# A change to a kernel

A Trainium2 kernel in raw Bass. Each change is traced through the code before it is run; then its result is given, and at the end why.

## The inputs

From the reference program:

~~~python
kernel_name = 'mk_flamingo_gated_d1_seqx_r8_ae8b08'
~~~

The reference program's inputs, by name, type and shape:

~~~text
x: float32 [128, 64, 128]
ctx_1024: float32 [128, 64, 128]
mask_BxS2_ik0: int32 [128, 64]
g_xattn: float32 [1]
g_ffn: float32 [1]
L0_xattn_WQ: float32 [128, 128]
L0_xattn_WK: float32 [128, 128]
L0_xattn_WV: float32 [128, 128]
L0_xattn_WO: float32 [128, 128]
L0_ffn_gate_w: float32 [8, 128]
L0_ffn_gate_b: float32 [8]
L0_ffn_w1: float32 [8, 128, 128]
L0_ffn_b1: float32 [8, 128]
L0_ffn_w3: float32 [8, 128, 128]
L0_ffn_b3: float32 [8, 128]
L0_ffn_w2: float32 [8, 128, 128]
L0_ffn_b2: float32 [8, 128]
L0_ffn_ws1: float32 [256, 128]
L0_ffn_bs1: float32 [256]
L0_ffn_ws3: float32 [256, 128]
L0_ffn_bs3: float32 [256]
L0_ffn_ws2: float32 [128, 256]
L0_ffn_bs2: float32 [128]
~~~

## The kernel

This version passes the check below. Parts that the changes do not touch are left out, as marked.

~~~python
import concourse.bass as bass
from concourse import mybir
from contextlib import ExitStack
BATCH, SEQ, DIM, HEADS = 128, 64, 128, 16
DK = DIM // HEADS
EXPERTS, INTER, TOPK, SHARED = 8, 128, 2, 256
TOKENS = BATCH * SEQ
TILE = 128
TILES = TOKENS // TILE
UT = 2
UNITS = TILES // UT
UTOK = UT * TILE
GT = 2 * UT
GROUPS = TILES // GT
NEG = -1.0e30
# ... lines 16 to 22 stand in the diff
SPARE = EXPERTS * REGION
ETILES = (TOPK * TOKENS // ETILE + EXPERTS - 1 + 1) // 2 * 2
SPARES = ETILES - TOPK * TOKENS // ETILE
PADS = EXPERTS + SPARES
WROW = 3 * INTER + 2 + DIM
# ... lines 28 to 30 left out
class At:
    def __init__(self, it, k):
        self.n = it * 2 + k
        self.half = it + k // 2
        self.par = k % 2
        self.known = isinstance(it, int)
    def exists(self):
        return (not self.known) or 0 <= self.n < UNITS
    def later_than(self, m):
        return (not self.known) or self.n >= m
class Links:
    def __init__(self, engine, sem):
        self.engine, self.sem, self.count, self.base = engine, sem, 0, 0
    def done(self, ins):
        ins.then_inc(self.sem, 1)
        self.count += 1
    def wait(self, apart=False):
        if apart:
            wait_apart(self.engine, (self.sem, self.base + self.count))
        else:
            self.engine.wait_ge(self.sem, self.base + self.count)
def wait_apart(engine, *waits):
    for s, v in waits:
        engine.wait_ge(s, v)
    engine.nop(nofuse=True)
def spread(ap, axis, n):
    wide = ap.unsqueeze(axis)
    shape = list(wide.shape)
    shape[axis] = n
    return wide.broadcast_to(shape)
def build_program(nc, x, inputs_t, mask, attention_w, shared_w, experts, consts, dest_rows, pad_rows, out):
    f32, bf16, i32, u32 = mybir.dt.float32, mybir.dt.bfloat16, mybir.dt.int32, mybir.dt.uint32
    ALU, ACT, AX = mybir.AluOpType, mybir.ActivationFunctionType, mybir.AxisListType
# ... lines 64 to 66 left out
    routed = nc.dram_tensor("routed_rows", [SPARE + SPARES * ETILE, ROW], f32, kind="Internal").ap()
    results = nc.dram_tensor("expert_results", [TOPK * TOKENS + PADS * ETILE, DIM], f32, kind="Internal").ap()
    ctx = ExitStack()
    with ctx:
# ... lines 71 to 74 left out
        X = sb("X", [128, TILES, DIM])
        X2T = sb("X2T", [128, TOKENS])
        CST = sb("CST", [128, consts.shape[1]])
        DEST = sb("DEST", [128, TOPK, TILES], i32)
        at = {}
        pos = 0
# ... lines 81 to 88 stand in the diff
        ONES = sb("ONES", [128, 128], bf16)
        TG = sb("TG", [128, 2])
        NM = sb("NM", [128, TILES])
        CARRY = sb("CARRY", [128, GT + 1, EXPERTS], bf16)
        AW = sb("AW", [128, attention_w.shape[1]])
        WQ_IN, WK, WV, WO = (AW[:, i * DIM:(i + 1) * DIM] for i in range(4))
        GW, GB = AW[:, 4 * DIM:4 * DIM + EXPERTS], AW[:, 4 * DIM + EXPERTS:4 * DIM + 2 * EXPERTS]
# ... lines 96 to 102 left out
        MI = sb("MI", [TILES, TILE], i32)
        MF = sb("MF", [TILES, TILE])
        loaded, shared_in, mask_float, mask_turned, setup = (sem(n) for n in (
            "loaded", "shared_in", "mask_float", "mask_turned", "setup"))
        BANKS = ctx.enter_context(nc.psum_tensor("BANKS", [128, 8, 512], f32))
        PS = [BANKS[:, i, :] for i in range(8)]
        with ExitStack() as own:
            def sa(name, shape, dt=f32):
                return own.enter_context(nc.sbuf_tensor(name, shape, dt))
            ST1, ST2 = sa("ST1", [128, UT, 6]), sa("ST2", [128, UT, 6])
            MV1, MV2 = sa("MV1", [128, UT, 2]), sa("MV2", [128, UT, 2])
            RS1, RS2, VE1, VE2 = (sa(n, [128, UT]) for n in ("RS1", "RS2", "VE1", "VE2"))
            RQ = sa("RQ", [128, 2, UT])
            HALFNEG, EPSV = sa("HALFNEG", [128, UT]), sa("EPSV", [128, UT])
            XCT = sa("XCT", [128, 2, 2, UTOK])
            QT = sa("QT", [128, 2 * UT, SEQ])
# ... lines 119 to 128 stand in the diff
            LG = sa("LG", [128, GT, EXPERTS])
            M8 = sa("M8", [128, GT, 8])
            I8 = sa("I8", [128, GT, 8], u32)
            IF = sa("IF", [128, GT, TOPK])
            OH = sa("OH", [128, GT, TOPK, EXPERTS])
            OHS = sa("OHS", [128, GT, EXPERTS], bf16)
            NL = sa("NL", [128, GT, EXPERTS + TOPK])
            EX = sa("EX", [128, GT, EXPERTS + TOPK])
            Z, RZ = sa("Z", [128, GT]), sa("RZ", [128, GT])
            RB = sa("RB", [128, GT, EXPERTS])
            OP = sa("OP", [128, GT, TOPK, EXPERTS])
# ... lines 140 to 167 stand in the diff
            HT = sa("HT", [128, 2, 2, ETILE])
            YB = sa("YB", [128, 2, 2, DIM])
            YW = sa("YW", [128, 2, 2, 2, DIM])
            SGS = sa("SGS", [128, 2, UTOK])
            HS = sa("HS", [128, 2, 2, UTOK])
            ZB = sa("ZB", [128, UT, DIM])
            TX, H, SH, ZP, YP = PS[0], PS[1:3], PS[3:5], PS[5], PS[6:8]
# ... lines 175 to 184 left out
            TRIPS = (UNITS - 6) // 2
# ... lines 186 to 244 left out
            def _(sp):
                def load_x(u):
                    sp.dma_start(X[:, tiles_of(u), :], x_tiles[:, tiles_of(u), :]).then_inc(x_in[u.par], 16)
                def load_t(u):
                    sp.dma_start(XCT[:, u.par, :, :], inputs_t[:, bass.ds(u.n * 2 * UTOK, 2 * UTOK)]).then_inc(t_in[u.par], 16)
# ... lines 250 to 255 left out
                def step(it, k):
                    e, f, i, u, w, v, y = around(it, k)
                    f2 = At(it, k + 3)
                    if f2.exists() and f2.later_than(2):
                        sp.wait_ge(x_in[f.par], 16 * (f.half + 1))
                        load_x(f2)
                        sp.wait_ge(v_ready, f.n + 1)
                        load_t(f2)
                    if v.exists() and v.par:
                        sp.wait_ge(x2t_out, v.n + 1)
                        sp.dma_start(X2T[:, bass.ds(v.half * (GT * TILE), GT * TILE)], X2G[:, :]).then_inc(x2t_saved, 16)
# ... lines 267 to 274 left out
                sp.wait_ge(scattered, 16 * TOPK * GT * GROUPS)
                def expert_step(it, j):
# ... lines 277 to 284 left out
                    for p in range(2):
                        row, expert = places[2 * p], nc.s_assert_within(
                            places[2 * p + 1], 0, EXPERTS - 1, skip_runtime_bounds_check_because=WITHIN)
                        sp.dma_start(XB[:, b, p, :, :], routed[bass.ds(row, ETILE), :].rearrange("(a p) c -> p a c", p=128)).then_inc(tiles_in[b], 16)
                        sp.dma_start(WB[:, b, p, :], experts[bass.ds(expert * 128, 128), :]).then_inc(tiles_in[b], 16)
                run_b(sp, expert_step)
            @block.tensor
            def _(pe):
                pe.wait_ge(loaded, 64)
# ... lines 294 to 300 stand in the diff
                        nc.tensor.matmul(S[g][:, :], IB[:, :], spread(spread(TRI[:, :], 1, HG), 1, UT), start=True, stop=False,
                                         skip_group_check=True)
                    for t in range(UT):
                        for g in pair:
                            for b in range(2):
                                rows = slice(32 * g, 32 * g + 32)
                                last = nc.tensor.matmul(
                                    S[g][SEQ * b:SEQ * b + SEQ, t * HG * SEQ:(t + 1) * HG * SEQ], QT[rows, 2 * t + b, :],
                                    KB[rows, 2 * t + b, :, :], start=False, stop=(t == 1), tile_position=(32 * g, SEQ * b),
# ... lines 310 to 331 stand in the diff
                    if i.exists():
                        pe.wait_ge(qk_out, 2 * (i.n + 1))
# ... lines 334 to 347 stand in the diff
                        for t in range(UT):
                            last = nc.tensor.transpose(T[0][:, UTOK + t * TILE:UTOK + (t + 1) * TILE], X2[:, v.par * UT + t, :], ident)
                        last.then_inc(x2t_ready, 1)
                    if i.exists():
# ... lines 352 to 374 stand in the diff
                        last.then_inc(wo_ready, 1)
                    if u.exists():
                        if v.exists():
                            pe.wait_ge(x2t_out, v.n + 1)
                        if i.exists() and not w.exists():
                            pe.wait_ge(v_out, 4 * (i.n + 1))
                        pe.wait_ge(exp_done, u.n * 2 + 1)
                        turn_p(u, 0)
                        turn_p(u, 1)
                    if f.exists():
                        pe.wait_ge(t_in[f.par], 16 * (f.half + 1))
                        if f.later_than(1):
                            pe.wait_ge(qk_out, 2 * f.n)
                        nc.tensor.matmul(M1[:, 0:UTOK], WQ[:, :], XCT[:, f.par, 0, :], start=True, stop=True)
# ... lines 389 to 410 stand in the diff
                    cols = X2T[:, bass.ds(unit * UTOK, UTOK)]
                    for c in range(2):
                        nc.tensor.matmul(banks[0][:, c * UTOK:(c + 1) * UTOK], WS1[:, c * 128:c * 128 + 128], cols, start=True, stop=True)
                    for c in range(2):
                        last = nc.tensor.matmul(banks[1][:, c * UTOK:(c + 1) * UTOK], WS3[:, c * 128:c * 128 + 128], cols,
                                                start=True, stop=True)
                    last.then_inc(sh_ready, 1)
                def outer(par):
                    for t in range(UT):
                        for c in range(2):
                            last = nc.tensor.matmul(ZP[:, t * DIM:(t + 1) * DIM], HS[:, par, c, t * TILE:(t + 1) * TILE],
                                                    WS2[:, c, :], start=(c == 0), stop=(c == 1))
                    last.then_inc(z_ready, 1)
# ... lines 424 to 436 left out
                def expert_step(it, j):
                    n = SLOTS * it + j
                    if is_step(it, j):
# ... lines 440 to 442 left out
                        for p in range(2):
                            cols = XTB[:, j % 2, p * ETILE:(p + 1) * ETILE]
# ... lines 445 to 451 left out
                    if is_step(it, j + 1):
# ... lines 453 to 456 left out
                        for p in range(2):
                            for a in range(2):
                                last = nc.tensor.transpose(TX[:, p * ETILE + a * 128:p * ETILE + a * 128 + 128],
                                                           XB[:, b, p, a, 0:DIM], ident)
                        last.then_inc(tx_ready, 1)
                    if later(it, j, 1):
                        for p in range(2):
# ... lines 464 to 466 left out
                            for a in range(2):
                                last = nc.tensor.matmul(YP[p][:, a * DIM:(a + 1) * DIM], HT[:, (j - 1) % 2, p, a * 128:a * 128 + 128],
                                                        WB[:, (j - 1) % SLOTS, p, 256:384], start=True, stop=True)
                            last.then_inc(y_ready, 1)
# ... lines 471 to 477 left out
            def _(act):
# ... lines 479 to 481 left out
                act.wait_ge(loaded, 64)
                nc.scalar.activation(TG[:, :], GATES, ACT.Tanh).then_inc(setup, 1)
                act.wait_ge(setup, 8)
                def copy(dst, src):
# ... lines 486 to 492 stand in the diff
                    for t in range(UT):
                        p = P[:, i.par, 2 * c:2 * c + 2, t * HG * SEQ:(t + 1) * HG * SEQ]
                        ins = nc.scalar.activation(p, p, ACT.Exp, scale=RQ[:, i.par, t:t + 1])
                    ins.then_inc(exp_done, 1)
                def masked_k(heads):
                    for h in heads:
                        ins = nc.scalar.activation(KB[:, :, h, :], M1[:, UTOK:2 * UTOK].rearrange("p (s k) -> p s k", k=SEQ),
                                                   ACT.Copy, scale=hmask[:, h:h + 1])
                    ins.then_inc(qk_out, 1)
                def step(it, k):
                    e, f, i, u, w, v, y = around(it, k)
# ... lines 504 to 514 stand in the diff
                            act.wait_ge(x2t_saved, 16 * v.half)
                        copy(X2G[:, v.par * UTOK:(v.par + 1) * UTOK], T[0][:, UTOK:2 * UTOK]).then_inc(x2t_out, 1)
                    if i.exists():
                        soften(i, 0)
                    if u.exists():
                        p_out(u, 0)
                        p_out(u, 1)
                    if f.exists():
                        act.wait_ge(qk_ready, f.n + 1)
                        copy(QT[:, :, :], M1[:, 0:UTOK])
# ... lines 525 to 529 left out
                        p_out(u, 3)
                    if f.exists():
                        masked_k((2, 3))
                        act.wait_ge(v_ready, f.n + 1)
                        if u.exists():
# ... lines 535 to 542 stand in the diff
                        if v.later_than(2) and not last_group(v):
                            act.wait_ge(scattered, 16 * TOPK * GT * v.half)
                        copy(stage_of(v)[:, :, :, 0:DIM], spread(X2[:, :, :], 1, TOPK)).then_inc(stage_x, 1)
                    if i.exists():
                        soften(i, 1)
                run(act, step)
                def gate(banks, m):
                    act.wait_ge(sh_ready, m + 1)
                    for c in range(2):
                        nc.scalar.activation(SGS[:, c, :], banks[0][:, c * UTOK:(c + 1) * UTOK], ACT.Silu,
# ... lines 553 to 559 left out
                def expert_step(it, j):
# ... lines 561 to 567 left out
                    if later(it, j, 1):
# ... lines 569 to 571 left out
                        for p in range(2):
                            act.wait_ge(yb_done, 2 * n - 1 + p)
                            for a in range(2):
                                nc.scalar.activation(YW[:, (j - 1) % 2, p, a, :], YB[:, p, a, :], ACT.Copy,
                                                     scale=XB[:, (j - 1) % SLOTS, p, a, DIM:DIM + 1]).then_inc(yw_done, 1)
                run_b(act, expert_step)
            @block.vector
# ... lines 579 to 594 stand in the diff
                dve.wait_ge(loaded, 64)
                nc.vector.tensor_scalar(MF[:, :], MI[:, :], 0.0, None, ALU.is_equal).then_inc(mask_float, 1)
                for dst, name in ((IB, "ident"), (TRI, "tri"), (RANK, "rank"), (ONES, "ones")):
                    nc.vector.tensor_copy(dst[:, :], at[name]).then_inc(setup, 1)
                dve.wait_ge(mask_turned, 1)
                nc.vector.tensor_copy(WQ[:, :], M1[:, 0:DIM]).then_inc(setup, 1)
                nc.vector.tensor_scalar(NM[:, :], M1[:, DIM:DIM + TILES], SCORE_SCALE, None, ALU.mult).then_inc(setup, 1)
                def statistics(rows, st, mv, done):
                    for t in range(UT):
                        last = nc.vector.bn_stats(st[:, t, :], rows[t])
                    own_v.done(last)
                    own_v.wait(apart=True)
# ... lines 607 to 620 stand in the diff
                    own_v.wait()
                    nc.vector.tensor_tensor(NL[:, :, 0:EXPERTS], LG[:, :, :], M8[:, :, 0:1].broadcast_to([128, GT, EXPERTS]),
                                            ALU.subtract)
                    nc.vector.tensor_tensor(NL[:, :, EXPERTS:], M8[:, :, 0:TOPK], M8[:, :, 0:1].broadcast_to([128, GT, TOPK]),
                                            ALU.subtract).then_inc(nl_done, 1)
                    for t in range(GT):
                        ins = nc.vector.max_index(I8[:, t, :], M8[:, t, :], LG[:, t, :])
                    own_v.done(ins)
                    own_v.wait()
                    own_v.done(nc.vector.tensor_copy(IF[:, :, :], I8[:, :, 0:TOPK]))
                    own_v.wait()
                    own_v.done(nc.vector.tensor_tensor(OH[:, :, :, :], spread(spread(iota8, 1, TOPK), 1, GT),
                                                       spread(IF[:, :, :], 3, EXPERTS), ALU.is_equal))
                    own_v.wait()
                    own_v.done(nc.vector.tensor_tensor(OHS[:, :, :], OH[:, :, 0, :], OH[:, :, 1, :], ALU.add))
                    own_v.wait()
                    for t in range(GT):
                        ins = nc.vector.tensor_tensor(CARRY[:, t + 1, :], CARRY[:, t, :], OHS[:, t, :], ALU.add)
                        if t < GT - 1:
                            own_v.done(ins)
                            own_v.wait()
                    ins.then_inc(oh_done, 1)
# ... lines 643 to 649 stand in the diff
                    dve.wait_ge(e_done, g1)
                    own_v.done(nc.vector.reduce_sum(Z[:, :], EX[:, :, 0:EXPERTS], AX.X))
                    own_v.wait()
                    own_v.done(nc.vector.reciprocal(RZ[:, :], Z[:, :]))
                    own_v.wait()
                    if w.later_than(2) and not last_group(w):
                        dve.wait_ge(scattered, 16 * TOPK * GT * w.half)
                    nc.vector.scalar_tensor_tensor(
                        out=stage_of(w)[:, :, :, DIM].rearrange("p s t -> p t s"), in0=EX[:, :, EXPERTS:], scalar=TG[:, 1:2],
                        in1=spread(RZ[:, :], 2, TOPK), op0=ALU.mult, op1=ALU.mult).then_inc(w_done, 1)
                    own_v.done(nc.vector.tensor_copy(CARRY[:, 0, :], CARRY[:, GT, :]))
                    dve.wait_ge(rank_used, g1)
                    own_v.done(nc.vector.tensor_tensor(OP[:, :, :, :], OH[:, :, :, :], spread(RB[:, :, :], 2, TOPK), ALU.mult))
                    own_v.wait()
                    own_v.done(nc.vector.reduce_sum(PF[:, :, :], OP[:, :, :, :], AX.X))
                    own_v.wait()
                    nc.vector.tensor_copy(index_of(w)[:, :, :].rearrange("p s t -> p t s"), PF[:, :, :]).then_inc(idx_done, 1)
                def softmax_shift(i, c):
                    banks = BANKS[:, 2 * c:2 * c + 2, :].rearrange("p g (c k) -> p g c k", c=8)
                    own_v.done(nc.vector.tensor_reduce(out=MX[:, 2 * c:2 * c + 2, :], in_=banks, axis=AX.X, op=ALU.max))
                    own_v.wait()
                    nc.vector.tensor_tensor(P[:, i.par, 2 * c:2 * c + 2, :].rearrange("p g (c k) -> p g c k", c=8), banks,
                                            spread(MX[:, 2 * c:2 * c + 2, :], 3, SEQ), ALU.subtract).then_inc(sub_done, 1)
                def list_tiles():
                    def chain(ins):
                        own_v.done(ins)
                        own_v.wait()
                    dve.wait_ge(count_ready, 1)
                    chain(nc.vector.tensor_copy(CI[:, :], M1[0:1, 0:EXPERTS]))
                    chain(nc.vector.tensor_scalar(NTI[:, :], CI[:, :], float(ETILE - 1), None, ALU.add))
                    chain(nc.vector.tensor_scalar(NTI[:, :], NTI[:, :], ETILE.bit_length() - 1, None, ALU.arith_shift_right))
                    chain(nc.vector.tensor_copy(NTF[:, :], NTI[:, :]))
                    chain(nc.vector.tensor_tensor(CUM8[:, :, :], spread(NTF[:, :], 1, EXPERTS),
                                                  tri8[0:1, :].rearrange("p (a b) -> p a b", a=EXPERTS), ALU.mult))
# ... lines 684 to 692 stand in the diff
                    nc.vector.tensor_scalar(META[:, :, 1], EOF[:, :], float(EXPERTS - 1), None, ALU.min).then_inc(meta_done, 1)
                def step(it, k):
                    e, f, i, u, w, v, y = around(it, k)
                    if i.exists():
                        dve.wait_ge(s_ready, 2 * i.n + 1)
                        softmax_shift(i, 0)
# ... lines 699 to 705 stand in the diff
                        if last_group(y):
                            list_tiles()
                    if w.exists():
                        dve.wait_ge(wo_ready, w.n + 1)
                        here = X[:, tiles_of(w), :]
                        nc.vector.scalar_tensor_tensor(
                            out=here, in0=M0[:, UTOK:UTOK + UT * DIM].rearrange("p (t d) -> p t d", t=UT), scalar=TG[:, 0:1],
                            in1=here, op0=ALU.mult, op1=ALU.add).then_inc(resid, 1)
                        wait_apart(dve, (resid, w.n + 1))
                        statistics([X[:, bass.ds(w.n * UT + t, 1), :] for t in range(UT)], ST2, MV2, stat2)
                    if i.exists():
                        dve.wait_ge(s_ready, 2 * i.n + 2)
                        softmax_shift(i, 1)
                    if v.exists() and v.par:
                        choose(v)
                    if y.exists() and y.par:
# ... lines 722 to 736 stand in the diff
                            dve.wait_ge(stage_x, w.half)
                            dve.wait_ge(x2t_ready, w.n)
                        for t in range(UT):
                            ins = nc.vector.tensor_scalar(
                                X2[:, w.par * UT + t, :], X[:, bass.ds(w.n * UT + t, 1), :], MV2[:, t, 0:1], RS2[:, t:t + 1],
                                ALU.subtract, ALU.mult)
                        ins.then_inc(xn2_done, 1)
                run(dve, step, own_v, DVE_LINKS)
                def shared_inner(banks, m, par):
                    for c in range(2):
                        dve.wait_ge(sgs_done, 2 * m + c + 1)
                        nc.vector.scalar_tensor_tensor(out=HS[:, par, c, :], in0=banks[1][:, c * UTOK:(c + 1) * UTOK], scalar=BS[:, 1, c:c + 1],
                                                       in1=SGS[:, c, :], op0=ALU.add, op1=ALU.mult).then_inc(hs_done, 1)
                def shared_result(m, has_former):
# ... lines 751 to 753 left out
                    nc.vector.tensor_tensor(ZB[:, :, :], ZP[:, 0:UT * DIM].rearrange("p (t d) -> p t d", t=UT),
                                            spread(BS2, 1, UT), ALU.add).then_inc(zb_done, 1)
                    dve.wait_ge(zb_done, m + 1)
                    here = X[:, bass.ds(m * UT, UT), :]
                    nc.vector.scalar_tensor_tensor(out=here, in0=ZB[:, :, :], scalar=TG[:, 1:2], in1=here, op0=ALU.mult,
                                                   op1=ALU.add).then_inc(x_done, 1)
# ... lines 760 to 768 left out
                def expert_step(it, j):
                    n = SLOTS * it + j
                    if is_step(it, j):
                        for p in range(2):
                            dve.wait_ge(sg_done, 2 * n + p + 1)
                            nc.vector.scalar_tensor_tensor(out=HT[:, j % 2, p, :], in0=H[p][:, ETILE:2 * ETILE], scalar=WB[:, j % SLOTS, p, 385:386],
                                                           in1=SG[:, p, :], op0=ALU.add, op1=ALU.mult).then_inc(ht_done, 1)
# ... lines 776 to 780 left out
                    if later(it, j, 1):
                        for p in range(2):
# ... lines 783 to 785 left out
                            nc.vector.tensor_tensor(YB[:, p, :, :], YP[p][:, 0:2 * DIM].rearrange("p (a d) -> p a d", a=2),
                                                    spread(WB[:, (j - 1) % SLOTS, p, 386:386 + DIM], 1, 2), ALU.add).then_inc(yb_done, 1)
                        if has_shared(it, j - 1):
                            shared_result(shared_unit(it, j - 1), True)
                run_b(dve, expert_step)
# ... lines 791 to 797 stand in the diff
                    own_p.wait()
                    return nc.gpsimd.tensor_tensor(rs[:, :], ve[:, :], HALFNEG[:, :], ALU.pow)
                def scatter(y, s):
                    for t in range(GT):
                        nc.gpsimd.indirect_dma_start(
                            routed[:, :], bass.IndirectOffsetOnAxis(ap=index_of(y)[:, s, t:t + 1], axis=0),
                            stage_of(y)[:, s, t, :], None).then_inc(scattered, 16)
                def step(it, k):
                    e, f, i, u, w, v, y = around(it, k)
                    placing = y.exists() and y.par
                    if f.exists():
                        pool.wait_ge(stat1, f.n + 1)
                        own_p.done(rstd(RS1, VE1, MV1))
                        wait_apart(pool, *[(exp_done, 2 * f.n - 2)] * f.later_than(2))
                        own_p.wait(apart=True)
                        nc.gpsimd.tensor_tensor(RQ[:, f.par, :], RS1[:, :], NM[:, tiles_of(f)], ALU.mult).then_inc(rq_done, 1)
                    if w.exists():
                        pool.wait_ge(stat2, w.n + 1)
                        rstd(RS2, VE2, MV2).then_inc(rs2_done, 1)
                    if placing:
                        if y.later_than(2) and not last_group(y):
                            pool.wait_ge(scattered, 16 * TOPK * GT * y.half)
                        nc.gpsimd.tensor_copy(stage_of(y)[:, :, :, DIM + 1].bitcast(i32), DEST[:, :, bass.ds(y.half * GT, GT)]).then_inc(stage_dest, 1)
                        wait_apart(pool, (stage_dest, y.half + 1), (stage_x, y.half + 1), (w_done, y.half + 1),
# ... lines 822 to 839 left out
        with ExitStack() as own:
# ... lines 841 to 855 left out
            def _(sp):
                def body(it, b, first):
# ... lines 858 to 860 left out
                    for s in range(TOPK):
# ... lines 862 to 864 left out
            def _(dve):
                def body(it, b, first):
# ... lines 867 to 870 left out
                    nc.vector.tensor_tensor(YSUM[:, b, :, :], YC[:, b, 0, :, :], YC[:, b, 1, :, :], ALU.add).then_inc(ysum_done, 1)
                    dve.wait_ge(ysum_done, n + 1)
                    here = X[:, bass.ds(n * CG, CG), :]
                    nc.vector.tensor_tensor(here, here, YSUM[:, b, :, :], ALU.add).then_inc(out_ready, 1)
                run_c(dve, body)
            @block.scalar
            def _(act):
                def body(it, b, first):
                    n = it * NB + b
                    act.wait_ge(out_ready, n + 1)
                    act.dma_start(out_tiles[:, bass.ds(n * CG, CG), :], X[:, bass.ds(n * CG, CG), :]).then_inc(stored, 16)
                run_c(act, body)
                act.wait_ge(stored, 16 * CSTEPS)
# ... lines 884 to 890 stand in the diff
        "ident": np.eye(128),
        "hmask": (p[:, None] // DK) % HG == np.arange(HG)[None, :],
        "iota8": np.tile(np.arange(EXPERTS), (128, 1)),
        "base8": np.tile(np.arange(EXPERTS) * REGION, (128, 1)),
        "tri8": np.tile((np.arange(EXPERTS)[None, :] <= np.arange(EXPERTS)[:, None]).reshape(1, -1), (128, 1)),
        "iota_tiles": np.tile(np.arange(ETILES), (128, 1)),
# ... lines 897 to 902 stand in the diff
    dest = np.arange(TOPK)[None, :, None] * TOKENS + np.arange(TILES)[None, None, :] * TILE + p[:, None, None]
    pad = np.zeros((PADS * ETILE, ROW), np.float32)
    pad.view(np.int32)[:, DIM + 1] = TOPK * TOKENS + np.arange(PADS * ETILE)
    return consts, dest.astype(np.int32), pad
def kernel(**inputs):
    import numpy as np
    import concourse.bacc as bacc
    from concourse.bass_utils import run_bass_kernel_spmd
    def w(name):
        return np.asarray(inputs["L0_ffn_" + name])
    consts, dest, pad = shape_constants(np)
    experts = np.concatenate([w("w1").transpose(0, 2, 1), w("w3").transpose(0, 2, 1), w("w2").transpose(0, 2, 1),
                              w("b1")[:, :, None], w("b3")[:, :, None],
                              np.broadcast_to(w("b2")[:, None, :], (EXPERTS, 128, DIM))], axis=2).reshape(EXPERTS * 128, WROW)
    inputs_t = np.stack([np.asarray(inputs[n]).reshape(UNITS, UTOK, DIM) for n in ("x", "ctx_1024")], axis=1)
    inputs_t = inputs_t.transpose(3, 0, 1, 2).reshape(DIM, UNITS * 2 * UTOK)
    def on_rows(a):
        return np.broadcast_to(np.asarray(a).reshape(1, -1), (128, np.asarray(a).size))
    def by_partition(a):
        return a.reshape(SHARED // 128, 128, -1).transpose(1, 0, 2).reshape(128, -1)
    attention_w = np.concatenate([np.asarray(inputs["L0_xattn_" + n]) for n in ("WQ", "WK", "WV", "WO")]
                                 + [w("gate_w").T, on_rows(w("gate_b")), on_rows(inputs["g_xattn"]), on_rows(inputs["g_ffn"])], axis=1)
    shared_w = np.concatenate([w("ws1").T, w("ws3").T, by_partition(w("ws2").T), by_partition(w("bs1")), by_partition(w("bs3")),
# ... lines 926 to 940 left out
~~~

## The check

Each version is built for the chip and then run in the instruction-level simulator with its race detector on. The run must end, and the outputs must be finite and agree with the reference within bounds. A version can fail by a data race, a semaphore race, a deadlock, NaN or inf, wrong values, a read of memory that it has not written, or a refusal by the build. The simulator fills memory that was never written with NaN and refuses most reads of bytes that still belong to an earlier tile.

## Change 1, to the kernel above

~~~diff
--- before.py
+++ after.py
@@ -16,7 +16,7 @@
 EPS = 1e-5
 SCORE_SCALE = float(DK) ** -0.5
 HG = 4
-VW = 2 * DK + 2
+GROUP_ROWS = HG * DK
 ROW = DIM + 2
 ETILE = 256
 REGION = TOKENS + ETILE
@@ -81,8 +81,8 @@
         for name, width in CONST_WIDTHS:
             at[name] = CST[:, pos:pos + width]
             pos += width
-        ident, hmask, iota8, base8, tri8, iota_tiles, CENTRE = (
-            at[n] for n in ("ident", "hmask", "iota8", "base8", "tri8", "iota_tiles", "centre"))
+        ident, hmask, iota8, base8, tri8, iota_tiles, CENTRE, head_ones = (
+            at[n] for n in ("ident", "hmask", "iota8", "base8", "tri8", "iota_tiles", "centre", "head_ones"))
         IB = sb("IB", [128, 128], bf16)
         TRI = sb("TRI", [128, SEQ], bf16)
         RANK = sb("RANK", [128, 128], bf16)
@@ -119,10 +119,9 @@
             KB = sa("KB", [128, 2 * UT, HG, SEQ])
             MX = sa("MX", [128, HG, 8])
             P = sa("P", [128, 2, HG, 512])
-            PT = sa("PT", [128, 2, 512])
-            VX = sa("VX", [128, 2, 2, UT, HEADS // 2, VW])
-            R = sa("R", [128, UT * 8, 2])
-            A = sa("A", [128, UT, DIM])
+            PT = sa("PT", [128, HG, 512])
+            VX = sa("VX", [128, 2, 2, UT, HEADS // 2, GROUP_ROWS])
+            R = sa("R", [128, UTOK])
             AT = sa("AT", [128, UTOK])
             X2 = sa("X2", [128, GT, DIM])
             X2G = sa("X2G", [128, GT * TILE])
@@ -140,28 +139,27 @@
             PF = sa("PF", [128, GT, TOPK])
             IDX, IDX_LAST = sa("IDX", [128, TOPK, GT], i32), sa("IDX_LAST", [128, TOPK, GT], i32)
             STAGE = sa("STAGE", [128, TOPK, GT, ROW])
-            STAGE_LAST = sa("STAGE_LAST", [128, TOPK, GT, ROW])
             S, T, M0, M1 = PS[0:4], PS[4:6], PS[6], PS[7]
             x_in = [sem("x_in0"), sem("x_in1")]
             t_in = [sem("t_in0"), sem("t_in1")]
             (consts_a, stat1, rq_done, qk_ready, qk_out, v_ready, v_out, s_ready,
-             sub_done, exp_done, t_ready, pt_out, pv_ready, norm_done, at_ready, at_out,
+             sub_done, exp_done, t_ready, pt_out, pv_ready, norm_done,
              wo_ready, resid, stat2, rs2_done, xn2_done, x2t_ready, x2t_out, x2t_saved, logits_ready, logits_used,
              nl_done, e_done, w_done, oh_done, rank_ready, rank_used, idx_done, stage_x, stage_dest, scattered,
              dve_own, pool_own) = (sem(n) for n in (
                  "consts_a", "stat1", "rq_done", "qk_ready", "qk_out",
-                 "v_ready", "v_out", "s_ready", "sub_done", "exp_done", "t_ready", "pt_out", "pv_ready", "norm_done", "at_ready", "at_out", "wo_ready", "resid", "stat2", "rs2_done",
+                 "v_ready", "v_out", "s_ready", "sub_done", "exp_done", "t_ready", "pt_out", "pv_ready", "norm_done", "wo_ready", "resid", "stat2", "rs2_done",
                  "xn2_done", "x2t_ready", "x2t_out", "x2t_saved", "logits_ready", "logits_used", "nl_done", "e_done",
                  "w_done", "oh_done", "rank_ready", "rank_used", "idx_done", "stage_x", "stage_dest", "scattered",
                  "dve_own", "pool_own"))
             CNT, CI, NTI, NTF = sa("CNT", [1, EXPERTS]), sa("CI", [1, EXPERTS], i32), sa("NTI", [1, EXPERTS], i32), sa("NTF", [1, EXPERTS])
             CUM8, INC, SKIP = sa("CUM8", [1, EXPERTS, EXPERTS]), sa("INC", [1, EXPERTS]), sa("SKIP", [1, EXPERTS])
             PAST = sa("PAST", [1, ETILES, EXPERTS])
-            PSKIP = sa("PSKIP", [1, ETILES, EXPERTS])
             EOF = sa("EOF", [1, ETILES])
             ROF, RO2 = sa("ROF", [1, ETILES]), sa("RO2", [1, ETILES])
             META = sa("META", [1, ETILES, 2], i32)
             XB = sa("XB", [128, SLOTS, 2, 2, ROW])
+            STAGE_LAST = XB[:, 0:TOPK, :, :, :].rearrange("p s a b c -> p s (a b) c")
             WB = sa("WB", [128, SLOTS, 2, WROW])
             XTB = sa("XTB", [128, 2, 2 * ETILE])
             SG = sa("SG", [128, 2, ETILE])
@@ -294,7 +292,7 @@
                 nc.tensor.matmul(M1[:, 0:DIM], CENTRE, WQ_IN, start=True, stop=True)
                 pe.wait_ge(mask_float, 1)
                 nc.tensor.transpose(M1[:, DIM:DIM + TILES], MF[:, :], ident[0:TILES, 0:TILES]).then_inc(mask_turned, 1)
-                pe.wait_ge(consts_a, 3)
+                pe.wait_ge(consts_a, 2)
                 pe.wait_ge(setup, 8)
                 def scores(i, pair):
                     for g in pair:
@@ -310,22 +308,29 @@
                                     skip_group_check=True)
                     last.then_inc(s_ready, 1)
                 def turn_p(u, g):
-                    if u.later_than(1) or g >= 2:
+                    if g >= 2:
                         pe.wait_ge(pt_out, u.n * 4 + g - 1)
                     for c in range(4):
                         last = nc.tensor.transpose(T[g % 2][:, 128 * c:128 * c + 128],
                                                    P[:, u.par, g, 128 * c:128 * c + 128], ident)
                     last.then_inc(t_ready, 1)
-                def p_v(u, g):
-                    pe.wait_ge(pt_out, u.n * 4 + g + 1)
+                def p_v(u):
+                    for t in range(UT):
+                        for b in range(2):
+                            for jp in range(2):
+                                for g in range(HG):
+                                    rows, cols = slice(32 * g, 32 * g + 32), slice((2 * t + b) * SEQ, (2 * t + b + 1) * SEQ)
+                                    c = (2 * t + jp) * 128 + SEQ * b
+                                    nc.tensor.matmul(M0[rows, cols], VX[:, u.par, b, t, 2 * g + jp, :], PT[:, g, c:c + SEQ],
+                                                     start=(jp == 0), stop=(jp == 1), tile_position=(0, 32 * g),
+                                                     skip_group_check=True)
                     for t in range(UT):
                         for jp in range(2):
-                            o = (t * 8 + g * 2 + jp) * VW
-                            for b in range(2):
-                                c = (2 * t + jp) * 128 + SEQ * b
-                                last = nc.tensor.matmul(M0[SEQ * b:SEQ * b + SEQ, o:o + VW], PT[:, g % 2, c:c + SEQ],
-                                                        VX[:, u.par, b, t, 2 * g + jp, :], start=True, stop=True,
-                                                        tile_position=(0, SEQ * b))
+                            for g in range(HG):
+                                last = nc.tensor.matmul(
+                                    M0[32 * g:32 * g + 32, UTOK + t * TILE:UTOK + (t + 1) * TILE], head_ones[:, jp * 32:jp * 32 + 32],
+                                    PT[:, g, (2 * t + jp) * 128:(2 * t + jp) * 128 + 128], start=(jp == 0), stop=(jp == 1),
+                                    tile_position=(0, 32 * g), skip_group_check=True)
                     return last
                 def step(it, k):
                     e, f, i, u, w, v, y = around(it, k)
@@ -334,14 +339,9 @@
                         if i.later_than(1):
                             pe.wait_ge(sub_done, 2 * i.n - 1)
                         scores(i, (0, 1))
-                    if w.exists():
-                        pe.wait_ge(norm_done, w.n + 1)
+                    if v.exists():
                         if i.exists():
                             pe.wait_ge(v_out, 4 * (i.n + 1))
-                        for t in range(UT):
-                            last = nc.tensor.transpose(T[0][:, t * TILE:(t + 1) * TILE], A[:, t, :], ident)
-                        last.then_inc(at_ready, 1)
-                    if v.exists():
                         pe.wait_ge(xn2_done, v.n + 1)
                         if not w.exists():
                             pe.wait_ge(x2t_out, v.n)
@@ -352,23 +352,25 @@
                         if i.later_than(1):
                             pe.wait_ge(sub_done, 2 * i.n)
                         scores(i, (2, 3))
+                    if w.exists():
+                        pe.wait_ge(norm_done, w.n + 1)
+                    if v.exists():
+                        pe.wait_ge(x2t_out, v.n + 1)
+                        if not w.exists():
+                            pe.wait_ge(resid, UNITS)
+                            pe.wait_ge(logits_used, v.n)
+                        for t in range(UT):
+                            c = v.par * UTOK + t * TILE
+                            last = nc.tensor.matmul(M0[:, t * EXPERTS:(t + 1) * EXPERTS], X2G[:, c:c + TILE], GW, start=True, stop=True)
+                        last.then_inc(logits_ready, 1)
                     if y.exists() and y.par:
                         pe.wait_ge(oh_done, y.half + 1)
-                        nc.tensor.matmul(M0[:, 0:GT * EXPERTS], RANK[:, :], OHS[:, :, :], start=True, stop=False)
-                        nc.tensor.matmul(M0[:, 0:GT * EXPERTS], ONES[:, :], CARRY[:, 0:GT, :], start=False,
-                                         stop=True).then_inc(rank_ready, 1)
-                    if v.exists() and v.par:
-                        pe.wait_ge(x2t_out, v.n + 1)
-                        for t in range(GT):
-                            last = nc.tensor.matmul(M0[:, t * EXPERTS:(t + 1) * EXPERTS], X2G[:, t * TILE:(t + 1) * TILE],
-                                                    GW, start=True, stop=True)
-                        last.then_inc(logits_ready, 1)
+                        if not v.exists():
+                            pe.wait_ge(logits_used, UNITS)
+                        ranks = M0[:, GT * EXPERTS:2 * GT * EXPERTS]
+                        nc.tensor.matmul(ranks, RANK[:, :], OHS[:, :, :], start=True, stop=False)
+                        nc.tensor.matmul(ranks, ONES[:, :], CARRY[:, 0:GT, :], start=False, stop=True).then_inc(rank_ready, 1)
                     if w.exists():
-                        pe.wait_ge(at_out, w.n + 1)
-                        if v.exists() and v.par:
-                            pe.wait_ge(logits_used, v.half + 1)
-                        if y.exists() and y.par:
-                            pe.wait_ge(rank_used, y.half + 1)
                         for t in range(UT):
                             last = nc.tensor.matmul(M0[:, UTOK + t * DIM:UTOK + (t + 1) * DIM], AT[:, t * TILE:(t + 1) * TILE], WO,
                                                     start=True, stop=True)
@@ -389,22 +391,22 @@
                         nc.tensor.matmul(M1[:, UTOK:2 * UTOK], WK, XCT[:, f.par, 1, :], start=True, stop=True).then_inc(qk_ready, 1)
                     if u.exists():
                         pe.wait_ge(exp_done, u.n * 2 + 2)
-                        if w.exists():
-                            pe.wait_ge(resid, w.n + 1)
-                        p_v(u, 0)
                         turn_p(u, 2)
-                        p_v(u, 1)
                         turn_p(u, 3)
-                        p_v(u, 2)
                     if f.exists():
-                        if f.later_than(1) and not u.exists():
+                        if u.exists():
+                            pe.wait_ge(pt_out, u.n * 4 + 3)
+                        elif f.later_than(1):
                             pe.wait_ge(v_out, 4 * f.n)
                         for t in range(UT):
                             last = nc.tensor.matmul(T[0][:, t * DIM:(t + 1) * DIM], XCT[:, f.par, 1, t * TILE:(t + 1) * TILE], WV,
                                                     start=True, stop=True)
                         last.then_inc(v_ready, 1)
                     if u.exists():
-                        p_v(u, 3).then_inc(pv_ready, 1)
+                        pe.wait_ge(pt_out, u.n * 4 + 4)
+                        if w.exists():
+                            pe.wait_ge(resid, w.n + 1)
+                        p_v(u).then_inc(pv_ready, 1)
                 run(pe, step)
                 nc.tensor.matmul(M1[:, 0:EXPERTS], ONES[:, :], CARRY[:, GT, :], start=True, stop=True).then_inc(count_ready, 1)
                 def inner(banks, unit):
@@ -486,7 +488,7 @@
                     return nc.scalar.activation(dst, src, ACT.Copy)
                 def p_out(u, g):
                     act.wait_ge(t_ready, u.n * 4 + g + 1)
-                    copy(PT[:, g % 2, :], T[g % 2][:, :]).then_inc(pt_out, 1)
+                    copy(PT[:, g, :], T[g % 2][:, :]).then_inc(pt_out, 1)
                 def soften(i, c):
                     act.wait_ge(sub_done, 2 * i.n + c + 1)
                     act.wait_ge(rq_done, i.n + 1)
@@ -504,11 +506,6 @@
                     if y.exists() and y.par:
                         act.wait_ge(nl_done, y.half + 1)
                         nc.scalar.activation(EX[:, :, :], NL[:, :, :], ACT.Exp).then_inc(e_done, 1)
-                    if w.exists():
-                        act.wait_ge(at_ready, w.n + 1)
-                        if v.exists():
-                            act.wait_ge(x2t_ready, v.n + 1)
-                        copy(AT[:, :], T[0][:, 0:UTOK]).then_inc(at_out, 1)
                     if v.exists():
                         act.wait_ge(x2t_ready, v.n + 1)
                         if not v.par and v.later_than(2):
@@ -535,8 +532,9 @@
                             act.wait_ge(pv_ready, u.n + 1)
                         for b in range(2):
                             for j in range(2):
-                                copy(VX[SEQ * j:SEQ * j + SEQ, f.par, b, :, :, DK * j:DK * j + DK],
-                                     T[0][SEQ * b:SEQ * b + SEQ, 0:UT * DIM].rearrange("p (t h c) -> p t h c", t=UT, c=16)
+                                to = VX[SEQ * j:SEQ * j + SEQ, f.par, b, :, :, :].rearrange("p t h c -> p (t h c)")
+                                to = to.rearrange("p (g x c) -> p g x c", x=4, c=2 * DK)[:, :, 0::3, DK * j:DK * j + DK]
+                                copy(to, T[0][SEQ * b:SEQ * b + SEQ, 0:UT * DIM].rearrange("p (g x c) -> p g x c", x=2, c=2 * DK)
                                      [:, :, :, DK * j:DK * j + DK]).then_inc(v_out, 1)
                     if v.exists() and v.par:
                         act.wait_ge(xn2_done, v.n + 1)
@@ -579,16 +577,8 @@
             def _(dve):
                 own_v = Links(dve, dve_own)
                 for p in range(2):
-                    own_v.done(nc.vector.memset(VX[:, p, :, :, :, :].rearrange("p b t h c -> p (b t h c)"), 0.0))
-                own_v.wait()
-                for j in range(2):
-                    for p in range(2):
-                        ins = nc.vector.memset(VX[SEQ * j:SEQ * j + SEQ, p, :, :, :, 2 * DK + j:2 * DK + j + 1].rearrange("p b t h c -> p (b t h) c"), 1.0)
-                        if p == 1:
-                            ins.then_inc(consts_a, 1)
-                        else:
-                            own_v.done(ins)
-                own_v.wait()
+                    ins = nc.vector.memset(VX[:, p, :, :, :, :].rearrange("p b t h c -> p (b t h c)"), 0.0)
+                ins.then_inc(consts_a, 1)
                 nc.vector.memset(EPSV[:, :], EPS)
                 nc.vector.memset(HALFNEG[:, :], -0.5).then_inc(consts_a, 1)
                 nc.vector.memset(CARRY[:, :, :], 0.0).then_inc(setup, 1)
@@ -607,14 +597,13 @@
                     for t in range(UT):
                         last = nc.vector.bn_aggr(mv[:, t, :], st[:, t, :])
                     last.then_inc(done, 1)
-                def take_logits(w):
-                    g1 = w.half + 1
-                    dve.wait_ge(logits_ready, g1)
-                    nc.vector.tensor_tensor(LG[:, :, :], M0[:, 0:GT * EXPERTS].rearrange("p (t e) -> p t e", t=GT),
-                                            spread(GB, 1, GT), ALU.add).then_inc(logits_used, 1)
+                def take_logits(v):
+                    dve.wait_ge(logits_ready, v.n + 1)
+                    nc.vector.tensor_tensor(LG[:, v.par * UT:(v.par + 1) * UT, :], M0[:, 0:UT * EXPERTS].rearrange("p (t e) -> p t e", t=UT),
+                                            spread(GB, 1, UT), ALU.add).then_inc(logits_used, 1)
                 def choose(w):
                     g1 = w.half + 1
-                    wait_apart(dve, (logits_used, g1))
+                    wait_apart(dve, (logits_used, 2 * g1))
                     for t in range(GT):
                         ins = nc.vector.max(M8[:, t, :], LG[:, t, :])
                     own_v.done(ins)
@@ -643,7 +632,7 @@
                 def take_ranks(w):
                     g1 = w.half + 1
                     dve.wait_ge(rank_ready, g1)
-                    nc.vector.tensor_tensor(RB[:, :, :], M0[:, 0:GT * EXPERTS].rearrange("p (t e) -> p t e", t=GT),
+                    nc.vector.tensor_tensor(RB[:, :, :], M0[:, GT * EXPERTS:2 * GT * EXPERTS].rearrange("p (t e) -> p t e", t=GT),
                                             spread(base8, 1, GT), ALU.add).then_inc(rank_used, 1)
                 def place(w):
                     g1 = w.half + 1
@@ -684,9 +673,9 @@
                     chain(nc.vector.reduce_sum(INC[:, :], CUM8[:, :, :], AX.X))
                     chain(nc.vector.tensor_scalar(SKIP[:, :], NTF[:, :], -float(ETILE), float(REGION), ALU.mult, ALU.add))
                     chain(nc.vector.tensor_tensor(PAST[:, :, :], spread(iota_tiles[0:1, :], 2, EXPERTS), spread(INC[:, :], 1, ETILES), ALU.is_ge))
-                    chain(nc.vector.tensor_tensor(PSKIP[:, :, :], PAST[:, :, :], spread(SKIP[:, :], 1, ETILES), ALU.mult))
                     chain(nc.vector.reduce_sum(EOF[:, :], PAST[:, :, :], AX.X))
-                    chain(nc.vector.reduce_sum(ROF[:, :], PSKIP[:, :, :], AX.X))
+                    chain(nc.vector.tensor_tensor(PAST[:, :, :], PAST[:, :, :], spread(SKIP[:, :], 1, ETILES), ALU.mult))
+                    chain(nc.vector.reduce_sum(ROF[:, :], PAST[:, :, :], AX.X))
                     chain(nc.vector.scalar_tensor_tensor(out=RO2[:, :], in0=iota_tiles[0:1, :], scalar=float(ETILE), in1=ROF[:, :],
                                                          op0=ALU.mult, op1=ALU.add))
                     chain(nc.vector.tensor_copy(META[:, :, 0], RO2[:, :]))
@@ -699,7 +688,9 @@
                     if f.exists():
                         wait_apart(dve, (x_in[f.par], 16 * (f.half + 1)), *[(rq_done, f.n)] * f.later_than(1))
                         statistics([X[:, bass.ds(f.n * UT + t, 1), :] for t in range(UT)], ST1, MV1, stat1)
-                    if v.exists() and v.par:
+                    if w.exists():
+                        dve.wait_ge(wo_ready, w.n + 1)
+                    if v.exists():
                         take_logits(v)
                     if y.exists() and y.par:
                         take_ranks(y)
@@ -722,15 +713,9 @@
                         place(y)
                     if u.exists():
                         dve.wait_ge(pv_ready, u.n + 1)
-                        if u.later_than(1):
-                            dve.wait_ge(at_ready, u.n)
-                        heads = M0[:, 0:UT * 8 * VW].rearrange("p (h c) -> p h c", c=VW)
-                        own_v.done(nc.vector.reciprocal(R[:, :, :], heads[:, :, 2 * DK:VW]))
+                        own_v.done(nc.vector.reciprocal(R[:, :], M0[:, UTOK:2 * UTOK]))
                         own_v.wait()
-                        nc.vector.tensor_tensor(
-                            A[:, :, :].rearrange("p t (h j c) -> p (t h) j c", j=2, c=DK),
-                            heads[:, :, 0:2 * DK].rearrange("p h (j c) -> p h j c", j=2), spread(R[:, :, :], 3, DK),
-                            ALU.mult).then_inc(norm_done, 1)
+                        nc.vector.tensor_tensor(AT[:, :], M0[:, 0:UTOK], R[:, :], ALU.mult).then_inc(norm_done, 1)
                     if w.exists():
                         dve.wait_ge(rs2_done, w.n + 1)
                         if not w.par and w.later_than(2):
@@ -791,7 +776,7 @@
             @block.gpsimd
             def _(pool):
                 own_p = Links(pool, pool_own)
-                pool.wait_ge(consts_a, 3)
+                pool.wait_ge(consts_a, 2)
                 pool.wait_ge(setup, 8)
                 def rstd(rs, ve, mv):
                     own_p.done(nc.gpsimd.tensor_tensor(ve[:, :], mv[:, :, 1], EPSV[:, :], ALU.add))
@@ -884,7 +869,7 @@
 DVE_LINKS, POOL_LINKS = 23, 6
 CONST_WIDTHS = (("ident", 128), ("hmask", HG), ("iota8", EXPERTS), ("base8", EXPERTS), ("tri8", EXPERTS * EXPERTS),
                 ("iota_tiles", ETILES), ("tri", SEQ), ("rank", 128), ("ones", 128),
-                ("centre", DIM))
+                ("centre", DIM), ("head_ones", 64))
 def shape_constants(np):
     p = np.arange(128)
     tables = {
@@ -897,6 +882,7 @@
         "tri": np.where(np.arange(SEQ)[None, :] > p[:, None] % SEQ, NEG, 0.0),
         "rank": p[:, None] < p[None, :],
         "ones": np.ones((128, 128)),
+        "head_ones": np.arange(64)[None, :] // 32 * 2 + p[:, None] // SEQ == np.arange(64)[None, :] % 32 // DK,
         "centre": np.eye(DIM) - 1.0 / DIM,
     }
     consts = np.concatenate([tables[n].astype(np.float32) for n, _ in CONST_WIDTHS], axis=1)
~~~

### Trace

1. The diff in order.
 - Constants: `VW` goes and `GROUP_ROWS = HG * DK` = 32 comes in. `head_ones` (64 columns) joins `CST`.
 - Buffers: `PT` has 4 slots, `VX` is 32 wide, `R` is [128, 256], `A` goes. `STAGE_LAST` becomes a view of `XB`, and `PSKIP` goes.
 - Semaphores: `at_ready` and `at_out` go, and `consts_a` is waited at 2.
 - PE: `turn_p` loses a wait. `p_v` is rewritten into `M0` (PS[6]). The `A` transposes go. Logits come per unit, ranks move to `M0[:, 32:64]`, and `p_v(u)` moves last.
 - ACT: `p_out` writes slot g, the `AT` copy goes, and the V copy gets a new pattern.
 - DVE: memsets, `take_logits`, `take_ranks`, `list_tiles`, a new `wo_ready` wait, and `AT` written directly.
 - Pool waits `consts_a` at 2.

2. Unit offsets. The line defining `around` is left out, so offsets come from the waits.
 - `pe.wait_ge(qk_out, 2 * f.n)` and `2 * (i.n + 1)` fit f = i+1.
 - `exp_done, 2 * f.n - 2` protects a parity buffer last used by f-2.
 - The removed `dve.wait_ge(at_ready, u.n)`, beside `at_ready` at `w.n + 1`, gives w = u-1.
 - `xn2_done` for w is produced after `wo_ready` of that step, while PE waits `xn2_done, v.n + 1` before issuing WO, so v = w-1. The guard `if not w.exists()` inside `if v.exists()` agrees.
 - With i = 2, this gives f = 3, u = 1, w = 0, and v = -1, which does not exist.

3. Does the V pattern put heads in the right columns? `to` splits 8*32 columns per tile into (g, x, 16). The slice `0::3` keeps x = 0 (h = 2g, columns 0-15) and x = 3 (h = 2g+1, columns 16-31). The source gives head 4g+2x+j. Both sides are 64 x 8 x 2 x 8. The rest stays zero from the memset, covered by `consts_a`. The arithmetic closes: row 32g+8(2jp+j)+d equals 8*head+d, the order WO expects.

4. Denominators. `head_ones[p, col]` is 1 where 2*jp + p//64 equals the head in its group. `PT` partitions are (j, key), so each row gets its own head's sum. Numerator column (2t+b)*64 and denominator column 256+128t+64b match for `M0[:, 0:UTOK] * R`. `head_ones` sits in `CST`, and `pe.wait_ge(loaded, 64)` precedes its use.

5. Do the `start` flags wipe partial sums? The Trainium skill's PSUM page says `first_mm` clears bits over the bank for the written quadrants, leaving data. In quadrant g, jp = 0 starts and jp = 1 is the next write there; other g values touch other quadrants. Each pair finishes before the next start, so this closes.

6. `M0` between PE and DVE. PE issues logits, ranks and WO, then `wo_ready`. DVE waits `wo_ready, w.n + 1` before `take_logits`, so its reads begin after all three writes. `p_v(u)` waits `resid, w.n + 1`, which follows both takes on DVE. Before logits, `norm_done, w.n + 1` covers the normalisation read. In the tail, v = 31 has no w and waits `resid, UNITS`; then y = 31 waits `logits_used, UNITS`. Closed.

7. Counts. DVE links over two steps: statistics 4, softmax 4, choose 8, place 5, reciprocal 2. That is 23, equal to `DVE_LINKS`. `consts_a` has two increments, matching its waits. `choose` waits `2 * g1` after two unit increments per group.

8. `T[1]` in `turn_p(u, 1)`: its last reader is `p_out(u-1, 3)`. PE passed `pt_out, u.n * 4 + 4` for u-1 before `p_v(u-1)`, so the removed wait is replaced.

9. `T[0]` in `turn_p(u, 0)`. Its last writer is the V matmul of the previous step's f, read by four ACT copies that increment `v_out`. Which wait orders PE after those reads?
 - Before: `if w.exists():` held `pe.wait_ge(v_out, 4 * (i.n + 1))`; for no w, the line `if i.exists() and not w.exists():` held it.
 - After: the first wait sits under `if v.exists():`, while the second still tests `not w.exists()`.
 - i = 1, u = 0: w is absent, so the second waits for 8. Covered.
 - i = 3, v = 0: the first waits for 16. Covered, and so in middle trips.
 - i = 2, u = 1, w = 0, v = -1: the first is skipped because v does not exist, the second because w does. Nothing waits for `v_out` 12.

10. Could another wait at i = 2 imply it? ACT order in step i = 1 is: `soften(1, 0)`, `p_out`, QT, `masked_k`, wait `v_ready`, V copies of unit 2, `soften(1, 1)`.
 - `qk_out` 6 is met by `masked_k((2, 3))`, before the V copies.
 - `exp_done` at `u.n * 2 + 1` = 3 is met by `soften(1, 0)`, also before. Only 4 would follow the copies.
 - `sub_done` 3 and 4 come from DVE, which waits on no V copy.
 - `norm_done` 1 needs only `pv_ready` 1; the ACT copies also start from `pv_ready`, so they run beside it.
 - `pt_out` 4 precedes the V copies.
 Thus the transpose of `P` into `T[0]` is unordered with ACT's reads of columns 0:256 there. The PSUM page calls for guarding by bank and quadrant, so it is both an overwrite hazard and a bank collision.

11. Remaining places. `STAGE_LAST` over `XB`: SP waits for all scatters before loading `XB`, so it closes. `PAST` is reduced into `EOF` before the in-place product, each chained. For deadlock, `wo_ready` needs the previous step's DVE work plus this step's x2t copy on ACT, which comes before `soften`; no cycle appears.

12. Weighing. Layout, sums, link counts and `M0` order hold. The one open hole is step 9: at the w = 0 step, `turn_p(1, 0)` overwrites `T[0]` with no ordering against unit 2's V copies. It is missing on every schedule, so the race detector should report it early in the prologue.

Verdict before the run: it fails with a data race (chance of passing: 6 in 100).

### Result

The version failed with a data race.

~~~text
PsumBankConflict: PSUM bank conflict (core 0): PE WRITE(BANKS) and the earlier Activation READ(BANKS) both use PSUM bank 4, partitions 0-31, and nothing orders them: the earlier instruction is Activation instruction #39 and engine PE is only synchronized with Activation instructions through #37.
Prior Instruction I-3313 : ACT Activation out=[dt.float32@VX_set+131080:[[2048, 64], [64, 8], [48, 2], [1, 8]]] in=[dt.float32@BANKS_set+2056:[[4096, 64], [16, 16], [1, 8]], 0, 1, 0] func=ActivationFunctionType.Copy  update:S[v_out]++1
Current Instruction I-1233 :  PE Matmult wait:S[exp_done]>=3 out=[dt.float32@BANKS_set+2048:[[4096, 128], [1, 128]]] in=[dt.float32@CST_set:[[796, 128], [1, 128]], dt.float32@P_set+2048:[[4096, 128], [1, 128]]] start_tensor_calc=True stop_tensor_calc=True is_transpose=True tile_size=(128, 128) tile_position=(0, 0) 
~~~

## Trying a fix

Step 9 found this fault. `wait:S[exp_done]>=3` marks `turn_p(1, 0)` writing bank 4. The prior ACT instruction #39, `update:S[v_out]++1`, is unit 2's V copy with b = 0, j = 1; PE is ordered only through #37. A repair can supply `v_out` 12 when w exists but v does not.

~~~diff
--- before.py
+++ after.py
@@ -379,5 +379,5 @@
                         if v.exists():
                             pe.wait_ge(x2t_out, v.n + 1)
-                        if i.exists() and not w.exists():
+                        if i.exists() and not v.exists():
                             pe.wait_ge(v_out, 4 * (i.n + 1))
                         pe.wait_ge(exp_done, u.n * 2 + 1)
~~~

The guard becomes the exact complement of the earlier one, so every step with i and u waits for `v_out` before `T[0]` is overwritten. At i = 2 the count is 12; the copies need only `v_ready` 3 and `pv_ready` 1, both issued by PE in the previous step, so no cycle appears. No semaphore count or space changes. The remaining risk is a second fault hidden behind this early stop, in the new `M0` layout or the `STAGE_LAST` view; their recount closes. Chance of passing: 87 in 100.

The patched version passed the check.

The pass confirms that the wait missing at i = 2 was the fault and that no second fault for the simulator hid behind it; the patched version was not run on a chip. The patch cures the race and adds only the order needed: of the steps with i and u, the guard changes the outcome at i = 2 alone. All of the change's new layout stays, and the printed lines show no other place to mend.

## Why change 1 failed

The Trainium skill's PSUM page gives the rule: a TensorE write and a ScalarE read of one bank and quadrant at the same time raise `PSUM_COLLISION` and spoil data. A chip would be harmed if the two overlap (not run). Before the change the first `v_out` wait stood under `if w.exists():` and the second under `not w.exists()`, so the two covered every step with i and u.

The trace in hindsight. The verdict before the run was right. Step 9 decided it, by running i = 1, 2 and 3; step 10 ruled out the other waits as substitutes.

One phrase of step 9 is too wide: "Its last writer is the V matmul". When v exists, the `X2` transposes write `T[0]` columns 256 to 511 after it, guarded by `x2t_out`. It holds at the failing step, where v does not exist.

Step 2 inferred its offsets from the waits, since `around` is left out; the message's `exp_done` count agrees with u = 1 at that step. The pass of the patched version settles, for the simulator, the doubts of steps 3 to 8 and 11.

To carry over. When a change moves a semaphore wait under a different stage's condition, and a second wait was written as its complement, check that the waits together still cover every step that needs the order, and run the pipeline's first trips, where one stage exists and the next does not.
